# A change to a kernel

A Trainium2 kernel in raw Bass. Each change is traced through the code before it is run; then its result is given, and at the end why.

## The inputs

From the reference program:

~~~python
kernel_name = 'mk_recurrent_d1_jaxref_r4_7fabcd'
_drawn_inputs = setup_inputs
def setup_inputs(seed: int=0):
    np.random.seed(seed)
    _w = jnp.asarray
    def _L0_attn_setup():
        import jax, jax.numpy as jnp
        import numpy as np
        B, S, D = (4, 512, 256)
        SCALE = 1.0 / np.sqrt(D)
        key = jax.random.key(seed)
        k1, k2, k3 = jax.random.split(key, 3)
        x = jax.random.normal(k1, (B, S, D), dtype=jnp.float32)
        bound = 1.0 / np.sqrt(D)
        W_qk = jax.random.uniform(k2, (D, D), minval=-bound, maxval=bound, dtype=jnp.float32)
        W_v = jax.random.uniform(k3, (D, D), minval=-bound, maxval=bound, dtype=jnp.float32)
        alibi_slope = jnp.full((1,), 0.5, dtype=jnp.float32)
        return {'x': x, 'W_qk': W_qk, 'W_v': W_v, 'alibi_slope': alibi_slope}
    _L0_attn_in = _L0_attn_setup()
    def _L0_ffn_setup():
        import math
        import jax, jax.numpy as jnp
        import numpy as np
        B, S, D, F, E = (8, 512, 256, 1024, 8)
        CAPACITY_FACTOR = 1.0
        key = jax.random.key(seed)
        k1, k2, k3, k4 = jax.random.split(key, 4)
        x = jax.random.normal(k1, (B, S, D), dtype=jnp.float32)
        Wr = jax.random.normal(k2, (D, E), dtype=jnp.float32) * (1.0 / math.sqrt(D))
        W1 = jax.random.normal(k3, (E, D, F), dtype=jnp.float32) * (1.0 / math.sqrt(D))
        W2 = jax.random.normal(k4, (E, F, D), dtype=jnp.float32) * (1.0 / math.sqrt(F))
        return {'x': x, 'Wr': Wr, 'W1': W1, 'W2': W2}
    _L0_ffn_in = _L0_ffn_setup()
    _d = {'L0_attn_x': _L0_attn_in['x'], 'L0_attn_W_qk': _L0_attn_in['W_qk'], 'L0_attn_W_v': _L0_attn_in['W_v'], 'L0_attn_alibi_slope': _L0_attn_in['alibi_slope'], 'L0_ffn_Wr': _L0_ffn_in['Wr'], 'L0_ffn_W1': _L0_ffn_in['W1'], 'L0_ffn_W2': _L0_ffn_in['W2']}
    _x0 = _d['L0_attn_x']
    _d['L0_attn_x'] = jax.random.normal(jax.random.fold_in(jax.random.key(seed), 1), (2, 2048, 256), dtype=_x0.dtype)
    del _x0
    return _d
def setup_inputs(seed=0):
    import zlib
    import numpy as np
    out = dict(_drawn_inputs(seed))
    spreads = {}
    factors = {'L0_attn_W_qk': 3.262}
    for name, (base, spread) in spreads.items():
        noise = np.random.default_rng([zlib.crc32(name.encode()), seed]).standard_normal(out[name].shape)
        drawn = base * np.exp(spread * noise) if base else spread * noise
        out[name] = jnp.asarray(drawn.astype(out[name].dtype))
    for name, factor in factors.items():
        out[name] = (out[name] * factor).astype(out[name].dtype)
    return out
~~~

## The kernel

This version passes the check below. Parts that the changes do not touch are left out, as marked.

~~~python
from contextlib import ExitStack
import concourse.bass as bass
from concourse import mybir
P = 128
B, S, D = 2, 2048, 256
E, F = 8, 1024
T = B * S
CAP = T // E
KD = D // P
NT = S // P
TILES = B * NT
GT = 4
GTOK = GT * P
NG = NT // GT
GROUPS = B * NG
NF = F // P
SJ = CAP // P
ROW = D + 8
PCOL, TCOL = 0, 1
NOWHERE = float(1 << 20)
PIECE = 512
WCOLS = KD * F
PIECES = WCOLS // PIECE
X_UP = 2.0 ** 2
ACC_DOWN = 2.0 ** -8 / X_UP
W_TOP = 14
E_TOP = 4
UNDO = 2.0 ** 8
SM_SCALE = 2.0 ** -4
P_UP = 2.0 ** 14
VCOLS = D + 2
EPS = 1e-5
HALVED = 6
PICK, SPLIT, QRY, VAL = -2, -1, 0, KD
RANK = HALVED
UNITS = HALVED + 1
LATE = GROUPS - 1
REST = TILES - GT
HB = 4
NX = 3
LEAD = 2
SPLIT_AT = {1: (0, 1), 2: (2,), 3: (3,), 4: (4,), 5: (5,), 6: (6, 7)}
MAX_AT = {2: (0, 1), 3: (2, 3), 4: (4, 5), 5: (6, 7)}
# ... lines 44 to 47 left out
ALU = mybir.AluOpType
ACT = mybir.ActivationFunctionType
AX = mybir.AxisListType
def chunks(t):
    return t % NT // GT + 1 if 0 <= t < TILES else 0
def chunk_no(t, c):
    return sum(chunks(k) for k in range(t)) + c
def chunk_blocks(t, c):
    return GT if c < chunks(t) - 1 else t % GT + 1
def key_slot(b, g):
    return g if g else b * NG
def coming(t):
    return chunks(t + 1) if t + 1 != REST else 0
def left(t):
    return chunks(t - 1) if t != REST else 0
def layer_kernel(nc, x, w_qk, w_v, slope, w_r, w_e, out, slots, rows, tops, gates):
    with ExitStack() as ctx:
        def sb(name, shape, dt=F32):
            return ctx.enter_context(nc.sbuf_tensor(name, shape, dt))
        def sem(name):
            return ctx.enter_context(nc.semaphore(name))
        ident = sb("ident", [P, P])
        before = sb("before", [P, P], F16)
# ... lines 71 to 73 left out
        bias = sb("bias", [P, S])
        slope_c = sb("slope_c", [P, 1])
# ... lines 76 to 86 left out
        bias_mul = sb("bias_mul", [P, 1])
        value_mul = sb("value_mul", [P, 1])
        logit_mul = sb("logit_mul", [P, 1])
# ... lines 90 to 109 left out
        xT = sb("xT", [P, NG + 1, GT, 2 * KD, P], F16)
        v_h = sb("v_h", [P, NG + 1, GT, VCOLS], F16)
        even = sb("even", [P, 4 * KD])
        v_l = sb("v_l", [P, NG + 1, GT, D], F16)
        qT_h = [sb(f"qT_h{k}", [P, KD, GTOK], F16) for k in range(2)]
        qT_l = [sb(f"qT_l{k}", [P, KD, GTOK], F16) for k in range(2)]
        logits = sb("logits", [P, GT, E])
        lmax = sb("lmax", [P, GT])
        below = sb("below", [P, GT, E])
        lexp = sb("lexp", [P, GT, E])
        lsum = sb("lsum", [P, GT])
        key = sb("key", [P, GT, E])
        kmax = sb("kmax", [P, GT])
# ... lines 123 to 169 left out
        bank = [ctx.enter_context(nc.psum_tensor(f"bank{k}", [P, 512], F32)) for k in range(8)]
# ... lines 171 to 177 left out
        slope_in = sem("slope_in")
# ... lines 179 to 199 left out
        bias_made = sem("bias_made")
        masked = sem("masked")
        small_scaled = sem("small_scaled")
# ... lines 203 to 205 left out
        bias_raw = sem("bias_raw")
# ... lines 207 to 215 left out
        xn_lo = sem("xn_lo")
# ... lines 217 to 220 left out
        bias_rest = sem("bias_rest")
        xn_rest = sem("xn_rest")
        below_made = sem("below_made")
# ... lines 224 to 268 left out
        def score_bank(t, n):
            return aux[n % 2] if t == REST else sc_ps[n % 2]
        def least(t):
            return cmin[:, t % 2, 0:1] if chunks(t) == 1 else rmin[:, t % 2:t % 2 + 1]
        def steps(t):
            return range(max(coming(t), chunks(t), left(t)))
        def last_step(t, c):
            return c == len(steps(t)) - 1
        def units_after(t, c):
            g, j = t // GT + 1, t % GT
            first, last = c == 0, last_step(t, c)
            early = {0: [(1, QRY), (1, QRY + 1), (0, PICK)], 1: [(1, VAL), (1, VAL + 1), (0, RANK)],
                     2: [(1, VAL + 2), (1, VAL + 3)], 3: [(1, PICK)] * last, 4: [(1, RANK)] * first}.get(t, [])
            if g >= LATE or t < GT:
                mine = []
            elif j == 0:
                mine = [QRY, QRY + 1] * last
            else:
                mine = [[VAL, VAL + 1], [VAL + 2, VAL + 3], [RANK]][j - 1] * (last if t % NT == GT - 1 else first)
            later = [(n, SPLIT) for n in SPLIT_TILE if (t, c) == (SPLIT_TILE[n], 0 if n == NG + 2 else len(steps(t)) - 1)]
            end = {REST - 8: [SPLIT] * first,
                   REST - 5: [VAL, VAL + 1] * last,
                   REST - 4: [VAL + 2, VAL + 3] * first + [RANK] * last,
                   REST - 2: [QRY, QRY + 1] * last}.get(t, [])
            return early + [(g, n) for n in mine] + later + [(LATE, n) for n in end]
        SPLIT_TILE = {2: 2, 3: 6, 4: 10, 5: 13, 6: 15}
        STATS_TILE = {0: 2, 4: 3, 8: 4, 11: 5, 13: 6, 14: 7}
        FIRST_MAX, FIRST_SCALE, FIRST_SPLIT = (8, 8, 9, 9, 10, 10, 11, 11), 12, (13, 13, 13, 14, 14, 14, 15, 15)
        SECOND_MAX = (23, 24, 25, 25, 25, 26, 26, 27)
        SECOND_LOAD = 16
        FIRST_ROWS = REST - 2
        in_order = [(0, n) for n in range(RANK)]
        in_order += [(g, n) for t in range(REST) for c in steps(t) for g, n in units_after(t, c) if n >= QRY]
        in_halves = [(g, n) for g, n in in_order if n < RANK]
        def unit_no(g, n):
            return in_order.index((g, n))
        def half_no(g, n):
            return in_halves.index((g, n))
        def part(n, t, c):
            return [k for k in range(n) if k * len(steps(t)) // n == c]
        def share(tiles, t, c):
            at = [q for q in range(2 * PIECES) if tiles[q] == t]
            return [at[k] for k in part(len(at), t, c)]
        def piece(q):
            return q // PIECES, slice(q % PIECES * PIECE, (q % PIECES + 1) * PIECE)
        def parts(g):
            step = {0: 1, 1: 2}.get(g, GT)
            return [slice(j, j + step) for j in range(0, GT, step)]
        def parts_to(g, j):
            return {0: j + 1, 1: GT + 1 + j // 2}.get(g, GT + 1 + g)
        def turned_to(g):
            return ((g - 2) // NX + 1) * GT * 16
        def apart(eng):
            eng.sem_inc(passed, 1)
        @block.sync
        def _(sp):
# ... lines 325 to 327 left out
            sp.dma_start(slope_c[:, :], slope.rearrange("(o n) -> o n", o=1).partition_broadcast(P)
                         ).then_inc(slope_in, 16)
            def spread(e):
                sp.wait_ge(w_maxed, e + 1)
                sp.dma_start(tops[e, 0:2 * P].rearrange("(p m) -> p m", m=2), wmax[:, :]).then_inc(w_put, 16)
                sp.wait_ge(w_put, e * 16 + 16)
                sp.dma_start(wall[:, :], tops[e, 0:2 * P].partition_broadcast(P)).then_inc(w_spread, 16)
            def turn(g):
                at = key_slot(g // NG, g % NG)
                if g > NG:
                    sp.wait_ge(score_full, chunk_no(NT, 0))
                for j in range(GT):
                    sp.wait_ge(xn_lo, parts_to(g, j))
                    sp.dma_start_transpose(xT[:, at, j, :, :], halves[g % NX][:, j, :]).then_inc(xT_in[g % NX], 16)
            def group_out(g):
                k, n = g % 2, (g // 2 + 1) * 16
                sp.wait_ge(x_in[k], n)
                sp.dma_start(out_g[g], xg[k][:, :, :]).then_inc(out_first[k], 16)
                sp.dma_start(rows_g[g][:, :, 0:D], xg[k][:, :, :]).then_inc(rows_x[k], 16)
            def group_in(g):
                k, n = g % 2, (g // 2 + 1) * 16
                sp.wait_ge(xn_made, parts_to(g, GT - 1))
                if g == 1:
                    sp.wait_ge(xn_rest, 1)
                sp.wait_ge(out_first[k], n)
                sp.wait_ge(rows_x[k], n)
                sp.dma_start(xg[k][:, :, :], x_g[g + 2]).then_inc(x_in[k], 16)
            def group_s(g):
                sp.wait_ge(s_made, g * GT + GT)
                sp.dma_start(rows_g[g][:, :, D:2 * D], so[g % 2][:, :, :]).then_inc(rows_s[g % 2], 16)
            def next_rows(e):
                k = e % 2
                if e >= 2:
                    sp.wait_ge(h_full, (e - 1) * NF)
                    sp.wait_ge(idx_made, e - 1)
                sp.dma_start(enote[k][:, :, :], slots_e[e][:, :, D:ROW]).then_inc(enote_in[k], 16)
                sp.dma_start_transpose(xeT[k][:, :, :], slots_r[e]).then_inc(xeT_in[k], 16)
            def next_weights(e):
                k = e % 2
                sp.wait_ge(w_lo, (e - 1) * 2 * PIECES)
                sp.dma_start(wraw[k][:, :, :], w_k[e]).then_inc(w_in[k], 16)
# ... lines 369 to 401 left out
            def gates_out(e):
                sp.wait_ge(gate_made, (e + 1) * SJ + 2 * SJ)
                sp.dma_start(gates_e[e], gate[:, :, :]).then_inc(gates_put, 16)
# ... lines 405 to 421 left out
        def _(pool):
            g_ = nc.gpsimd
            count = [0]
            def step(ins):
                count[0] += 1
                ins.then_inc(pool_step, 1)
            def settle():
                pool.wait_ge(pool_step, count[0])
# ... lines 430 to 451 left out
            g_.iota(bias[:, :], pattern=[[1, S]], base=P - S, channel_multiplier=-1,
                    allow_small_or_imprecise_dtypes=True).then_inc(bias_raw, 1)
            def inverse(g):
                k = g % 2
                pool.wait_ge(var_made, g + 1)
                if g:
                    pool.wait_ge(rstd_made, g)
                step(g_.tensor_tensor(rec[:, :], var[k][:, :], power[:, :], ALU.pow))
                settle()
                step(g_.tensor_tensor(sq[:, :], rec[:, :], rec[:, :], ALU.mult))
                settle()
                step(g_.tensor_tensor(sqv[:, :], sq[:, :], var[k][:, :], ALU.mult))
                settle()
                step(g_.tensor_scalar(newton[:, :], sqv[:, :], -0.5, 1.5, ALU.mult, ALU.add))
                settle()
                g_.tensor_tensor(rstd[k][:, :], newton[:, :], rec[:, :], ALU.mult).then_inc(rstd_made, 1)
            def normed(g):
                pool.wait_ge(rstd_made, g + 1)
                pool.wait_ge(xn_lo, parts_to(g - 1, GT - 1))
                for j in range(GT):
                    last = g_.tensor_scalar(xn[:, j, :], xg[g % 2][:, j, :], mv[g % 2][:, j, 0:1],
                                            rstd[g % 2][:, j:j + 1], ALU.subtract, ALU.mult)
                last.then_inc(xn_made, 1)
            def route(g):
                pool.wait_ge(aux_read, unit_no(g, RANK) + 1)
                step(g_.tensor_tensor(place[:, :, :], counts[:, 0:GT, :],
                                      taken[:, :].unsqueeze(1).to_broadcast([P, GT, E]), ALU.add))
# ... lines 479 to 491 left out
                step(g_.tensor_scalar(keep[:, :], room[:, :], 0.0, None, ALU.is_lt))
                settle()
                step(g_.tensor_tensor(kept[:, :], far[:, :], keep[:, :], ALU.mult))
                settle()
                g_.tensor_scalar(slot_idx[g % NX][:, :], kept[:, :], NOWHERE, None, ALU.add).then_inc(slot_made, 1)
            inverse(0)
            inverse(1)
            pool.wait_ge(bias_made, 1)
            g_.affine_select(out=bias[:, S - P:S], in_=bias[:, S - P:S], compare_op=ALU.is_ge, fill=-3e38,
                             base=0, pattern=[[-1, P]], channel_multiplier=1).then_inc(masked, 1)
            pool.wait_ge(rstd_made, 2)
            pool.wait_ge(xn_lo, parts_to(0, GT - 1))
            g_.tensor_scalar(xn[:, GT - 1, :], xg[1][:, GT - 1, :], mv[1][:, GT - 1, 0:1], rstd[1][:, GT - 1:GT],
                             ALU.subtract, ALU.mult).then_inc(xn_rest, 1)
            g_.tensor_scalar(bias[:, 0:S - GTOK], bias[:, 0:S - GTOK], slope_c[:, 0:1], bias_mul[:, 0:1],
                             ALU.mult, ALU.mult).then_inc(bias_rest, 1)
            pool.sem_inc(gate_made, 2 * SJ)
            pool.sem_inc(done_made, SJ)
            pool.sem_inc(put_over, 1)
            for g in range(GROUPS):
                k = g % NX
                if g == 0:
# ... lines 514 to 518 left out
                if g == NG:
                    for n in (NG + 2, NG + 3):
                        inverse(n)
                        normed(n)
                pool.wait_ge(xn_lo, parts_to(g, GT - 1))
                if g >= NX:
                    pool.wait_ge(slots_out[k], g // NX * GT * 16)
# ... lines 526 to 537 left out
            def fetch(e, k, j):
                g_.indirect_dma_start(
                    back[k][j][:, :], None, rows[:, :],
                    bass.IndirectOffsetOnAxis(ap=get_idx[k][:, j:j + 1], axis=0)).then_inc(back_in[j], 16)
# ... lines 542 to 550 left out
            def put(e, k, j):
                pool.wait_ge(done_made, e * SJ + j + 1 + SJ)
                apart(pool)
                g_.indirect_dma_start(
                    out[:, :], bass.IndirectOffsetOnAxis(ap=put_idx[k][:, j:j + 1], axis=0),
                    back[k][j][:, 0:D], None, bounds_check=REST * P - 1, oob_is_err=False
                    ).then_inc(out_put[j], 16)
            def put_landed(e):
                for j in range(SJ):
                    pool.wait_ge(out_put[j], e * 16 + 16)
                pool.sem_inc(put_over, 1)
# ... lines 562 to 597 left out
        def _(dve):
            v = nc.vector
            count = [0]
            def step(ins):
                count[0] += 1
                ins.then_inc(dve_step, 1)
                dve.wait_ge(dve_step, count[0])
            def norm_stats(g, tiles):
                k = g % 2
                if 0 in tiles:
                    dve.wait_ge(x_in[k], (g // 2 + 1) * 16)
                for j in tiles:
                    last = v.bn_stats(stats[:, j, :], xg[k][:, j, :])
                if tiles:
                    step(last)
            def norm_var(g):
                if g >= 2:
                    dve.wait_ge(xn_made, parts_to(g - 2, GT - 1))
                    if g == 3:
                        dve.wait_ge(xn_rest, 1)
                for j in range(GT):
                    last = v.bn_aggr(mv[g % 2][:, j, :], stats[:, j, :])
                step(last)
                v.tensor_scalar(var[g % 2][:, :], mv[g % 2][:, :, 1], EPS, None, ALU.add).then_inc(var_made, 1)
            def normed(g, j):
                dve.wait_ge(rstd_made, g + 1)
                if g:
                    dve.wait_ge(xn_hi, parts_to(g - 1, GT - 1))
                k = g % 2
                last = v.tensor_scalar(xn[:, j, :], xg[k][:, j, :], mv[k][:, j, 0:1], rstd[k][:, j:j + 1],
                                       ALU.subtract, ALU.mult)
                if g == 0 or j:
                    last.then_inc(xn_made, 1)
            def split(g):
                k = g % NX
                if g >= NX:
                    dve.wait_ge(slots_out[k], g // NX * GT * 16)
                    if g - NX < 2:
                        dve.wait_ge(x_turned, (g - NX) * 2 + 2)
                    else:
                        dve.wait_ge(xT_in[k], turned_to(g - NX))
                for j in parts(g):
                    dve.wait_ge(xn_hi, parts_to(g, j.start))
                    v.scalar_tensor_tensor(xn_l[k][:, j, :], xn[:, j, :], X_UP, xn_h[k][:, j, :],
                                           ALU.mult, ALU.subtract).then_inc(xn_lo, 1)
            def rear(g):
                dve.wait_ge(x_turned, 2 * g + 2)
                v.tensor_copy(xT[:, g, 2:4, :, :].rearrange("p j k t -> p (j k t)"), x_ps[1][:, :]
                              ).then_inc(xT_rear, 1)
# ... lines 647 to 653 left out
            def scales(top, exp, up, dn, bits=W_TOP):
                step(v.tensor_scalar(exp, top, 2.0 ** -100, None, ALU.max))
                step(v.tensor_scalar(exp.bitcast(I32), exp.bitcast(I32), 0x7F800000, None, ALU.bitwise_and))
                step(v.tensor_scalar(up.bitcast(I32), exp.bitcast(I32), float((2 * 127 + bits) << 23), -1.0,
                                     ALU.subtract, ALU.mult))
                step(v.tensor_scalar(dn.bitcast(I32), exp.bitcast(I32), float(bits << 23), None, ALU.subtract))
# ... lines 660 to 662 left out
            step(v.tensor_reduce(small_row[:, :], small_turn, AX.X, ALU.max))
            v.tensor_copy(small_rep[:, :], small_row[:, 0:1].to_broadcast([3, P])).then_inc(small_repeated, 1)
            for j in range(GT):
                normed(0, j)
            dve.wait_ge(small_spread, 1)
            scales(small_back, small_exp[:, :], small_up[:, :], small_dn[:, :])
            v.tensor_scalar(bias_mul[:, :], small_up[:, 0:1], X_UP / (SM_SCALE * UNDO), None, ALU.mult
                            ).then_inc(small_scaled, 1)
            def query_weights():
                dve.wait_ge(small_hi, 1)
                v.scalar_tensor_tensor(wqk_l[:, :, :], wsmall[:, 0], small_up[:, 0:1], wqk_h[:, :, :],
                                       ALU.mult, ALU.subtract).then_inc(ready, 1)
            def value_weights():
                dve.wait_ge(small_hi, 2)
                v.scalar_tensor_tensor(wvr_l[:, :, D:D + E], wsmall[:, 2, :, 0:E], small_up[:, 2:3],
                                       wvr_h[:, :, D:D + E], ALU.mult, ALU.subtract)
                for k in range(KD):
                    dve.wait_ge(small_hi, 3 + k)
                    last = v.scalar_tensor_tensor(wvr_l[:, k, 0:D], tr_ps[k][:, 0:D], small_up[:, 1:2],
                                                  wvr_h[:, k, 0:D], ALU.mult, ALU.subtract)
                last.then_inc(values_ready, 1)
            def bias_table():
                dve.wait_ge(bias_raw, 1)
                dve.wait_ge(slope_in, 16)
                v.tensor_scalar(bias[:, S - GTOK:S], bias[:, S - GTOK:S], slope_c[:, 0:1], bias_mul[:, 0:1], ALU.mult,
                                ALU.mult).then_inc(bias_made, 1)
            def unit(g, n):
                if n == SPLIT:
                    split(g)
                    return
                if n == PICK:
                    choose(g)
                    return
                u = unit_no(g, n)
                a, at = aux[u % 2], key_slot(g // NG, g % NG)
                if n < HALVED:
                    dve.wait_ge(hi_made, half_no(g, n) + 1)
                if n < VAL:
                    v.scalar_tensor_tensor(qT_l[g % 2][:, n - QRY, :], a[:, :], ACC_DOWN, qT_h[g % 2][:, n - QRY, :],
                                           ALU.mult, ALU.subtract).then_inc(aux_read, 1)
                elif n < RANK:
                    j = n - VAL
                    v.scalar_tensor_tensor(v_l[:, at, j, :], a[:, 0:D], ACC_DOWN, v_h[:, at, j, 0:D],
                                           ALU.mult, ALU.subtract).then_inc(aux_read, 1)
                    if j == GT - 1 and g >= 2:
                        choose(g)
                else:
                    dve.wait_ge(aux_full, u + 1)
                    v.tensor_copy(counts[:, :, :], a[:, 0:(GT + 1) * E].rearrange("p (j e) -> p j e", e=E)
                                  ).then_inc(aux_read, 1)
            def choose(g):
                dve.wait_ge(logits_made, g * GT + GT)
                if g:
                    dve.wait_ge(slot_made, g)
                step(v.tensor_reduce(lmax[:, :], logits[:, :, :], AX.X, ALU.max))
                v.tensor_tensor(below[:, :, :], logits[:, :, :], lmax[:, :].unsqueeze(2).to_broadcast([P, GT, E]),
                                ALU.subtract).then_inc(below_made, 1)
                dve.wait_ge(below_made, g + 1)
                step(v.scalar_tensor_tensor(key[:, :, :], below[:, :, :], 0.0, ranks[:, :, :],
                                            ALU.is_equal, ALU.mult))
                step(v.tensor_reduce(kmax[:, :], key[:, :, :], AX.X, ALU.max))
                v.tensor_tensor(chosen[:, :, :], key[:, :, :], kmax[:, :].unsqueeze(2).to_broadcast([P, GT, E]),
# ... lines 725 to 728 left out
                v.reciprocal(note[g % NX][:, :, PCOL], lsum[:, :]).then_inc(prob_set, 1)
            def score(t, c):
                n, w, k = chunk_no(t, c), chunk_blocks(t, c) * P, t % 2
                lo = S - P - t % NT * P + c * GTOK
                dve.wait_ge(score_full, n + 1)
                if (t, c) == (GT, 0):
                    dve.wait_ge(bias_rest, 1)
                last = v.tensor_tensor_reduce(sc[:, k, c * GTOK:c * GTOK + w], score_bank(t, n)[:, 0:w],
                                              bias[:, lo:lo + w], score_mul[:, 0:1], 3e38, ALU.add, ALU.min,
                                              cmin[:, k, c:c + 1])
                last.then_inc(score_read, 1)
                if c == chunks(t) - 1:
                    dve.wait_ge(score_read, n + 1)
                    if c:
                        v.tensor_reduce(rmin[:, k:k + 1], cmin[:, k, 0:c + 1], AX.X, ALU.min
                                        ).then_inc(least_made, 1)
                    else:
                        dve.sem_inc(least_made, 1)
            def low(t, c):
                n, w = chunk_no(t, c), chunk_blocks(t, c) * P
                cols = slice(c * GTOK, c * GTOK + w)
                dve.wait_ge(pT_hi, n + 1)
                v.scalar_tensor_tensor(pT_l[:, t % 2, cols], tr_ps[n % 2][:, 0:w], P_UP, pT_h[:, t % 2, cols],
                                       ALU.mult, ALU.subtract).then_inc(pT_lo, 1)
            def finish(t):
                k, g = t % 2, t // GT
                dve.wait_ge(pv_full, t + 1)
                step(v.reciprocal(rinv[:, k:k + 1], pv_ps[k][:, D:D + 1]))
                if t >= REST + 2:
                    j = t - REST
                    v.scalar_tensor_tensor(last_s[:, j, :], pv_ps[k][:, 0:D], rinv[:, k:k + 1], last_g[:, j, :],
                                           ALU.mult, ALU.mult).then_inc(s_made, 1)
                    dve.wait_ge(s_made, t + 1)
                    dve.wait_ge(last_x, 16)
                    v.tensor_tensor(last_s[:, j, :], last_s[:, j, :], last_in[:, j, :], ALU.add).then_inc(mixed_dve, 1)
                    return
                if t % GT == 0 and g >= 2:
                    dve.wait_ge(rows_s[g % 2], g // 2 * 16)
                v.tensor_scalar(so[g % 2][:, t % GT, :], pv_ps[k][:, 0:D], rinv[:, k:k + 1], value_mul[:, 0:1],
                                ALU.mult, ALU.mult).then_inc(s_made, 1)
            def largest(buf, q):
                m, cols = piece(q)
                last = v.tensor_reduce(pmax[:, m, q % PIECES:q % PIECES + 1], buf[:, m, cols], AX.X, ALU.max,
                                       apply_absolute_value=True)
                if q == 2 * PIECES - 1:
                    step(last)
                    v.tensor_reduce(wmax[:, :], pmax[:, :, :], AX.X, ALU.max).then_inc(w_maxed, 1)
            def repeat_top(e):
                dve.wait_ge(w_turned, e - 1)
                step(v.tensor_reduce(wrow[:, :], w_turn, AX.X, ALU.max))
                v.tensor_copy(wrep[:, :], wrow[:, 0:1].to_broadcast([2, P])).then_inc(w_repeated, 1)
            def scale(e, k):
                if e < 2:
                    dve.wait_ge(w_spread, e * 16 + 16)
                    step(v.tensor_reduce(wtop[:, :], wall[:, :].rearrange("p (q m) -> p m q", m=2), AX.X, ALU.max))
                    scales(wtop[:, :], wexp[:, :], wup[k][:, :], wdn[:, :], E_TOP)
                else:
                    dve.wait_ge(w_told, e - 1)
                    scales(w_back, wexp[:, :], wup[k][:, :], wdn[:, :], E_TOP)
                v.tensor_scalar(ymul[k][:, :], wdn[:, 0:1], wdn[:, 1:2], 1.0 / X_UP, ALU.mult, ALU.mult
                                ).then_inc(w_scaled, 1)
            def split_low(buf, e, k, q):
                m, cols = piece(q)
                dve.wait_ge(w_hi, e * 2 * PIECES + q + 1)
                v.scalar_tensor_tensor(w_l[k][:, m, cols], buf[:, m, cols], wup[k][:, m:m + 1], w_h[k][:, m, cols],
                                       ALU.mult, ALU.subtract).then_inc(w_lo, 1)
            def take_rows(e):
                k = e % 2
                dve.wait_ge(enote_in[k], e // 2 * 16 + 16)
                dve.wait_ge(w_scaled, e + 1)
                if e:
                    dve.wait_ge(put_over, e)
                v.tensor_scalar(pk[k][:, :], enote[k][:, :, PCOL], ymul[k][:, 0:1], None, ALU.mult)
                v.tensor_scalar(get_idx[k][:, :], enote[k][:, :, TCOL], float(REST * P - 1), None, ALU.min)
                v.tensor_copy(put_idx[k][:, :], enote[k][:, :, TCOL]).then_inc(idx_made, 1)
            def hidden(m, f):
                dve.wait_ge(h_hi, m + 1)
                v.scalar_tensor_tensor(hid_l[:, f % HB, :], sc_ps[f % 2][:, :], 0.0, hid_h[:, f % HB, :],
                                       ALU.max, ALU.subtract).then_inc(h_lo, 1)
            split(0)
            query_weights()
            rear(0)
            norm_stats(1, range(1, GT))
            norm_var(1)
            unit(0, QRY)
            bias_table()
            v.tensor_scalar(score_mul[:, :], small_dn[:, 0:1], -SM_SCALE * UNDO / X_UP, None, ALU.mult)
            v.tensor_scalar(value_mul[:, :], small_dn[:, 1:2], UNDO, None, ALU.mult)
            step(v.tensor_scalar(logit_mul[:, :], small_dn[:, 2:3], 1.0 / X_UP, None, ALU.mult))
            unit(0, QRY + 1)
            for j in range(GT - 1):
                normed(1, j)
            value_weights()
            split(1)
            dve.wait_ge(masked, 1)
            score(0, 0)
            unit(0, VAL)
            rear(1)
            for n in range(VAL + 1, RANK):
                unit(0, n)
            def tile(t):
                for c in steps(t):
                    if c < coming(t):
                        score(t + 1, c)
                    if c < chunks(t):
                        low(t, c)
                    if c == left(t) - 1:
                        finish(t - 1)
                    for g, n in units_after(t, c):
                        unit(g, n)
                    between(t, c)
            def between(t, c):
                if t in STATS_TILE:
# ... lines 842 to 890 left out
        def _(act):
            a_ = nc.scalar
            act.dma_start(xg[0][:, :, :], x_g[0]).then_inc(x_in[0], 16)
            act.dma_start(xg[1][:, :, :], x_g[1]).then_inc(x_in[1], 16)
            act.wait_ge(consts_made, 1)
            act.wait_ge(small_in, 48)
            act.dma_start(slots.rearrange("(k p) r -> p k r", p=P),
                          empty[:, :].unsqueeze(1).to_broadcast([P, T // P, ROW])).then_inc(slots_empty, 16)
            def split(g):
                k = g % NX
                if g >= NX:
                    act.wait_ge(slots_out[k], g // NX * GT * 16)
                    if g - NX < 2:
                        act.wait_ge(x_turned, (g - NX) * 2 + 2)
                    else:
                        act.wait_ge(xT_in[k], turned_to(g - NX))
                for j in parts(g):
                    act.wait_ge(xn_made, parts_to(g, j.start))
                    if g == 1 and j.stop == GT:
                        act.wait_ge(xn_rest, 1)
                    a_.activation(xn_h[k][:, j, :], xn[:, j, :], ACT.Copy, scale=X_UP).then_inc(xn_hi, 1)
            def chance(g):
                act.wait_ge(below_made, g + 1)
                a_.activation(lexp[:, :, :], below[:, :, :], ACT.Exp).then_inc(lexp_made, 1)
            def unit(g, n):
                if n == RANK:
                    return
                if n == SPLIT:
                    split(g)
                    return
                if n == PICK:
                    chance(g)
                    return
                u = unit_no(g, n)
                a, at = aux[u % 2], key_slot(g // NG, g % NG)
                act.wait_ge(aux_full, u + 1)
                if n < VAL:
                    a_.activation(qT_h[g % 2][:, n - QRY, :], a[:, :], ACT.Copy, scale=ACC_DOWN).then_inc(hi_made, 1)
                else:
                    if g and n == VAL:
                        act.wait_ge(below_made, g)
                    a_.activation(logits[:, n - VAL, :], a[:, D:D + E], ACT.Copy, scale=logit_mul[:, 0:1]
                                  ).then_inc(logits_made, 1)
                    a_.activation(v_h[:, at, n - VAL, 0:D], a[:, 0:D], ACT.Copy, scale=ACC_DOWN).then_inc(hi_made, 1)
                    if n == RANK - 1 and g >= 2:
                        chance(g)
            def probs(t, cs):
                k = t % 2
                act.wait_ge(least_made, t + 1)
                for c in cs:
                    cols = slice(c * GTOK, c * GTOK + chunk_blocks(t, c) * P)
                    a_.activation(sc[:, k, cols], sc[:, k, cols], ACT.Exp, bias=least(t), scale=-1.0
                                  ).then_inc(exp_made, 1)
            def high(t, c):
                n, w = chunk_no(t, c), chunk_blocks(t, c) * P
                act.wait_ge(turned, n + 1)
                a_.activation(pT_h[:, t % 2, c * GTOK:c * GTOK + w], tr_ps[n % 2][:, 0:w], ACT.Copy, scale=P_UP
                              ).then_inc(pT_hi, 1)
            def split_high(buf, e, k, q):
                m, cols = piece(q)
                act.wait_ge(w_scaled, e + 1)
                a_.activation(w_h[k][:, m, cols], buf[:, m, cols], ACT.Copy, scale=wup[k][:, m:m + 1]
                              ).then_inc(w_hi, 1)
            def hidden(m, f):
                act.wait_ge(h_full, m + 1)
                a_.activation(hid_h[:, f % HB, :], sc_ps[f % 2][:, :], ACT.Relu).then_inc(h_hi, 1)
            def small_highs():
                act.wait_ge(small_scaled, 1)
                a_.activation(wqk_h[:, :, :], wsmall[:, 0], ACT.Copy, scale=small_up[:, 0:1]).then_inc(small_hi, 1)
                front(0)
                a_.activation(wvr_h[:, :, D:D + E], wsmall[:, 2, :, 0:E], ACT.Copy, scale=small_up[:, 2:3]
                              ).then_inc(small_hi, 1)
                for k in range(KD):
                    act.wait_ge(wv_turned, k + 1)
                    a_.activation(wvr_h[:, k, 0:D], tr_ps[k][:, 0:D], ACT.Copy, scale=small_up[:, 1:2]
                                  ).then_inc(small_hi, 1)
            def front(g):
                act.wait_ge(x_turned, 2 * g + 1)
                a_.activation(xT[:, g, 0:2, :, :].rearrange("p j k t -> p (j k t)"), x_ps[0][:, :], ACT.Copy
                              ).then_inc(xT_front, 1)
            split(0)
            small_highs()
            unit(0, QRY)
            unit(0, QRY + 1)
            split(1)
            unit(0, VAL)
            probs(0, range(1))
            front(1)
            for n in range(VAL + 1, RANK):
                unit(0, n)
            def tile(t):
                for c in steps(t):
                    if c < chunks(t):
                        high(t, c)
                    if (t, c) == (REST, 1):
                        a_.activation(warm[:, 3:4], empty[:, 0:1], ACT.Exp)
                    ahead = min(coming(t), 2) if last_step(t, c) and (c or t % GT != 1) else 0
                    if ahead:
                        probs(t + 1, range(ahead))
                    for g, n in units_after(t, c):
                        unit(g, n)
                    for q in share(FIRST_SPLIT, t, c):
                        split_high(raw, 0, 0, q)
                if ahead < coming(t):
                    probs(t + 1, range(ahead, coming(t)))
            for t in range(REST):
                tile(t)
            act.wait_ge(consts_made, 1)
            a_.activation(warm[:, 0:1], empty[:, 0:1], ACT.Silu)
            for f in range(LEAD):
# ... lines 1001 to 1027 left out
        def _(pe):
            def product(ps, a_h, a_l, b_h, b_l, first, last, shared=False):
                pe.matmul(ps, a_h, b_h, start=first, stop=False, skip_group_check=shared)
                pe.matmul(ps, a_h, b_l, start=False, stop=False, skip_group_check=shared)
                return pe.matmul(ps, a_l, b_h, start=False, stop=last, skip_group_check=shared)
            def unit(g, n):
                if n < QRY:
                    return
                u = unit_no(g, n)
                a, at = aux[u % 2], key_slot(g // NG, g % NG)
                if u >= 2:
                    pe.wait_ge(aux_read, u - 1)
                if n == (VAL if g == LATE else QRY):
                    if g < 2:
                        pe.wait_ge(xT_front, g + 1)
                        pe.wait_ge(xT_rear, g + 1)
                    else:
                        pe.wait_ge(xT_in[g % NX], turned_to(g))
                    if g == 0:
                        pe.wait_ge(ready, 1)
                if n < VAL:
                    cols = slice((n - QRY) * P, (n - QRY + 1) * P)
                    for d in range(KD):
                        last = product(a[:, :], wqk_h[:, d, cols], wqk_l[:, d, cols],
                                       xT[:, at, :, d, :], xT[:, at, :, KD + d, :], d == 0, d == KD - 1)
                elif n < RANK:
                    if u == VAL:
                        pe.wait_ge(values_ready, 1)
                    j = n - VAL
                    for d in range(KD):
                        last = product(a[:, 0:D + E], xT[:, at, j, d, :], xT[:, at, j, KD + d, :],
                                       wvr_h[:, d, :], wvr_l[:, d, :], d == 0, d == KD - 1)
                else:
                    pe.wait_ge(chosen_made, g + 1)
                    pe.matmul(a[:, 0:GT * E], before[:, :], chosen[:, :, :], start=True, stop=False,
                              skip_group_check=True)
                    for j in range(GT - 1):
                        pe.matmul(a[:, (j + 1) * E:GT * E], ones[:, :],
                                  chosen[:, j:j + 1, :].to_broadcast([P, GT - 1 - j, E]),
                                  start=False, stop=False, skip_group_check=True)
                    for j in range(GT):
                        last = pe.matmul(a[:, GT * E:GT * E + E], ones[:, :], chosen[:, j, :], start=False,
                                         stop=j == GT - 1, skip_group_check=True)
                last.then_inc(aux_full, 1)
            def score(t, c):
                n, m, w, g = chunk_no(t, c), chunk_blocks(t, c), chunk_blocks(t, c) * P, t // GT
                at = key_slot(t // NT, c)
                if c == 0 and t % GT == 0:
                    pe.wait_ge(aux_read, unit_no(g, VAL - 1) + 1)
                if n >= 2:
                    pe.wait_ge(score_read, n - 1)
                rows_ = slice(t % GT * P, (t % GT + 1) * P)
                for d in range(KD):
                    last = product(score_bank(t, n)[:, 0:w], qT_h[g % 2][:, d, rows_], qT_l[g % 2][:, d, rows_],
                                   xT[:, at, 0:m, d, :], xT[:, at, 0:m, KD + d, :], d == 0, d == KD - 1)
                last.then_inc(score_full, 1)
            def turn(t, c):
                n = chunk_no(t, c)
                pe.wait_ge(exp_made, n + 1)
                if n >= 2:
                    pe.wait_ge(pT_lo, n - 1)
                for q in range(chunk_blocks(t, c)):
                    col = c * GTOK + q * P
                    last = pe.transpose(tr_ps[n % 2][:, q * P:(q + 1) * P], sc[:, t % 2, col:col + P], ident[:, :])
                last.then_inc(turned, 1)
# ... lines 1093 to 1109 left out
            def up(e, f, k, first=False):
                if f == 0:
                    pe.wait_ge(w_lo, e * 2 * PIECES + PIECES)
                    pe.wait_ge(xeT_in[k], e // 2 * 16 + 16)
                if not first:
                    pe.wait_ge(h_lo, e * NF + f - 1)
                for d in range(KD):
                    cols = slice(d * F + f * P, d * F + (f + 1) * P)
                    last = product(sc_ps[f % 2][:, :], w_h[k][:, 0, cols], w_l[k][:, 0, cols],
                                   xeT[k][:, d, :], xeT[k][:, KD + d, :], d == 0, d == KD - 1)
                last.then_inc(h_full, 1)
# ... lines 1121 to 1132 left out
            def warm_up(n):
                for _ in range(n):
                    pe.matmul(sc_ps[0][:, :], ones[:, :], before[:, :].unsqueeze(1).to_broadcast([P, 4, P]),
                              start=True, stop=True)
            def turn_x(g, h):
                if g:
                    pe.wait_ge(xT_rear if h else xT_front, 1)
                for j in range(2 * h, 2 * h + 2):
                    pe.wait_ge(xn_lo, parts_to(g, j))
                    for b in range(2 * KD):
                        at = (j % 2 * 2 * KD + b) * P
                        last = pe.transpose(x_ps[h][:, at:at + P], halves[g][:, j, b * P:(b + 1) * P], ident_h[:, :])
                last.then_inc(x_turned, 1)
# ... lines 1146 to 1156 left out
            pe.transpose(small_back, small_rep[:, :], ident[0:3, 0:3]).then_inc(small_spread, 1)
            warm_up(6)
            turn_x(0, 0)
            turn_x(0, 1)
            unit(0, QRY)
            unit(0, QRY + 1)
            score(0, 0)
            unit(0, VAL)
            turn_x(1, 0)
            unit(0, VAL + 1)
            turn_x(1, 1)
            unit(0, VAL + 2)
            unit(0, VAL + 3)
            def tile(t):
                for c in steps(t):
                    if c < coming(t):
                        score(t + 1, c)
                    if c < left(t):
                        values(t - 1, c)
                    if c < chunks(t):
                        turn(t, c)
                    for g, n in units_after(t, c):
                        unit(g, n)
# ... lines 1180 to 1223 left out
def kernel(**inputs):
# ... lines 1225 to 1227 left out
    def plain(name):
        return np.ascontiguousarray(np.asarray(inputs[name]))
# ... lines 1230 to 1237 left out
    args = [nc.dram_tensor(n, a.shape, mybir.dt.from_np(a.dtype), kind="ExternalInput").ap()
            for n, a in arrays.items()]
    args.append(nc.dram_tensor("out_0", (T, D), F32, kind="ExternalOutput").ap())
    args.append(nc.dram_tensor("slots", (T, ROW), F32).ap())
    args.append(nc.dram_tensor("rows", (REST * P, 2 * D), F32).ap())
    args.append(nc.dram_tensor("tops", (E + 1, 3 * P), F32).ap())
    args.append(nc.dram_tensor("gates", (T, D), F32).ap())
# ... lines 1245 to 1248 left out
~~~

## The check

Each version is built for the chip and then run in the instruction-level simulator with its race detector on. The run must end, and the outputs must be finite and agree with the reference within bounds. A version can fail by a data race, a semaphore race, a deadlock, NaN or inf, wrong values, a read of memory that it has not written, or a refusal by the build. The simulator fills memory that was never written with NaN and refuses most reads of bytes that still belong to an earlier tile. The race detector takes semaphore waits and drains, with what follows from them, as order. Queue order serves between TensorE's matmuls and transposes, except in the row-tile case below; on another engine it does not order a compute instruction's write after an earlier compute instruction's read, whatever the distance. It also counts as data races, when nothing orders them, two engines on one PSUM bank and 32-partition quadrant, reads included; two matmuls from different row tiles of one tiling mode into one bank and quadrant; and two Pool instructions in which different Q7 cores both read or both write the same 16 partitions, the cores being counted from each operand's start partition. A wait on an engine's compute instruction covers its earlier compute instructions. Most reads of SBUF or PSUM bytes last written under another tensor's name are refused, padding included.

## Change 1, to the kernel above

~~~diff
--- before.py
+++ after.py
@@ -277,25 +277,25 @@
         def units_after(t, c):
             g, j = t // GT + 1, t % GT
             first, last = c == 0, last_step(t, c)
-            early = {0: [(1, QRY), (1, QRY + 1), (0, PICK)], 1: [(1, VAL), (1, VAL + 1), (0, RANK)],
-                     2: [(1, VAL + 2), (1, VAL + 3)], 3: [(1, PICK)] * last, 4: [(1, RANK)] * first}.get(t, [])
+            early = {0: [(1, QRY), (1, QRY + 1)], 1: [(1, VAL), (1, VAL + 1), (0, PICK)],
+                     2: [(0, RANK), (1, VAL + 2), (1, VAL + 3)], 3: [(1, PICK)] * last, 4: [(1, RANK)] * first}.get(t, [])
             if g >= LATE or t < GT:
                 mine = []
             elif j == 0:
                 mine = [QRY, QRY + 1] * last
             else:
-                mine = [[VAL, VAL + 1], [VAL + 2, VAL + 3], [RANK]][j - 1] * (last if t % NT == GT - 1 else first)
-            later = [(n, SPLIT) for n in SPLIT_TILE if (t, c) == (SPLIT_TILE[n], 0 if n == NG + 2 else len(steps(t)) - 1)]
+                mine = [[VAL, VAL + 1], [VAL + 2, VAL + 3], [RANK]][j - 1] * (first if t % NT > GT and j == GT - 1 else last)
+            later = [(n, SPLIT) for n in SPLIT_TILE if (t, c) == (SPLIT_TILE[n], 1 if chunks(t) == GT else len(steps(t)) - 1)]
             end = {REST - 8: [SPLIT] * first,
                    REST - 5: [VAL, VAL + 1] * last,
                    REST - 4: [VAL + 2, VAL + 3] * first + [RANK] * last,
                    REST - 2: [QRY, QRY + 1] * last}.get(t, [])
             return early + [(g, n) for n in mine] + later + [(LATE, n) for n in end]
         SPLIT_TILE = {2: 2, 3: 6, 4: 10, 5: 13, 6: 15}
-        STATS_TILE = {0: 2, 4: 3, 8: 4, 11: 5, 13: 6, 14: 7}
-        FIRST_MAX, FIRST_SCALE, FIRST_SPLIT = (8, 8, 9, 9, 10, 10, 11, 11), 12, (13, 13, 13, 14, 14, 14, 15, 15)
-        SECOND_MAX = (23, 24, 25, 25, 25, 26, 26, 27)
-        SECOND_LOAD = 16
+        STATS_TILE = {4: 3, 8: 4, 11: 5, 13: 6, 14: 7}
+        FIRST_MAX, FIRST_SCALE, FIRST_SPLIT = (8, 8, 9, 9, 9, 10, 11, 11), 12, (13, 13, 13, 14, 15, 20, 21, 22)
+        SECOND_MAX = (25, 25, 26, 26, 26, 27, 27, 27)
+        SECOND_LOAD = 23
         FIRST_ROWS = REST - 2
         in_order = [(0, n) for n in range(RANK)]
         in_order += [(g, n) for t in range(REST) for c in steps(t) for g, n in units_after(t, c) if n >= QRY]
@@ -305,7 +305,11 @@
         def half_no(g, n):
             return in_halves.index((g, n))
         def part(n, t, c):
-            return [k for k in range(n) if k * len(steps(t)) // n == c]
+            tight = len(steps(t)) - (3 if coming(t) > chunks(t) else 2)
+            calm = [s for s in steps(t) if s != tight]
+            return [k for k in range(n) if calm[k * len(calm) // n] == c]
+        def ahead_of_low(t, c):
+            return 0 < c == chunks(t) < coming(t)
         def share(tiles, t, c):
             at = [q for q in range(2 * PIECES) if tiles[q] == t]
             return [at[k] for k in part(len(at), t, c)]
@@ -465,6 +469,9 @@
                 step(g_.tensor_scalar(newton[:, :], sqv[:, :], -0.5, 1.5, ALU.mult, ALU.add))
                 settle()
                 g_.tensor_tensor(rstd[k][:, :], newton[:, :], rec[:, :], ALU.mult).then_inc(rstd_made, 1)
+            def slope_bias(cols):
+                return g_.tensor_scalar(bias[:, cols], bias[:, cols], slope_c[:, 0:1], bias_mul[:, 0:1],
+                                        ALU.mult, ALU.mult)
             def normed(g):
                 pool.wait_ge(rstd_made, g + 1)
                 pool.wait_ge(xn_lo, parts_to(g - 1, GT - 1))
@@ -495,16 +502,20 @@
                 settle()
                 g_.tensor_scalar(slot_idx[g % NX][:, :], kept[:, :], NOWHERE, None, ALU.add).then_inc(slot_made, 1)
             inverse(0)
-            inverse(1)
+            pool.wait_ge(small_scaled, 1)
+            pool.wait_ge(slope_in, 16)
+            pool.wait_ge(bias_raw, 1)
+            slope_bias(slice(S - GTOK, S)).then_inc(bias_made, 1)
             pool.wait_ge(bias_made, 1)
             g_.affine_select(out=bias[:, S - P:S], in_=bias[:, S - P:S], compare_op=ALU.is_ge, fill=-3e38,
                              base=0, pattern=[[-1, P]], channel_multiplier=1).then_inc(masked, 1)
+            inverse(1)
             pool.wait_ge(rstd_made, 2)
             pool.wait_ge(xn_lo, parts_to(0, GT - 1))
             g_.tensor_scalar(xn[:, GT - 1, :], xg[1][:, GT - 1, :], mv[1][:, GT - 1, 0:1], rstd[1][:, GT - 1:GT],
                              ALU.subtract, ALU.mult).then_inc(xn_rest, 1)
-            g_.tensor_scalar(bias[:, 0:S - GTOK], bias[:, 0:S - GTOK], slope_c[:, 0:1], bias_mul[:, 0:1],
-                             ALU.mult, ALU.mult).then_inc(bias_rest, 1)
+            pool.wait_ge(xn_lo, parts_to(1, GT - 1))
+            slope_bias(slice(0, S - GTOK)).then_inc(bias_rest, 1)
             pool.sem_inc(gate_made, 2 * SJ)
             pool.sem_inc(done_made, SJ)
             pool.sem_inc(put_over, 1)
@@ -637,6 +648,9 @@
                     else:
                         dve.wait_ge(xT_in[k], turned_to(g - NX))
                 for j in parts(g):
+                    if g == 1 and j.start:
+                        dve.wait_ge(masked, 1)
+                        score(0, 0)
                     dve.wait_ge(xn_hi, parts_to(g, j.start))
                     v.scalar_tensor_tensor(xn_l[k][:, j, :], xn[:, j, :], X_UP, xn_h[k][:, j, :],
                                            ALU.mult, ALU.subtract).then_inc(xn_lo, 1)
@@ -681,11 +695,6 @@
                     last = v.scalar_tensor_tensor(wvr_l[:, k, 0:D], tr_ps[k][:, 0:D], small_up[:, 1:2],
                                                   wvr_h[:, k, 0:D], ALU.mult, ALU.subtract)
                 last.then_inc(values_ready, 1)
-            def bias_table():
-                dve.wait_ge(bias_raw, 1)
-                dve.wait_ge(slope_in, 16)
-                v.tensor_scalar(bias[:, S - GTOK:S], bias[:, S - GTOK:S], slope_c[:, 0:1], bias_mul[:, 0:1], ALU.mult,
-                                ALU.mult).then_inc(bias_made, 1)
             def unit(g, n):
                 if n == SPLIT:
                     split(g)
@@ -695,11 +704,15 @@
                     return
                 u = unit_no(g, n)
                 a, at = aux[u % 2], key_slot(g // NG, g % NG)
+                if g == 1 and n < VAL:
+                    norm_stats(2, range(2 * n, 2 * n + 2))
                 if n < HALVED:
                     dve.wait_ge(hi_made, half_no(g, n) + 1)
                 if n < VAL:
                     v.scalar_tensor_tensor(qT_l[g % 2][:, n - QRY, :], a[:, :], ACC_DOWN, qT_h[g % 2][:, n - QRY, :],
                                            ALU.mult, ALU.subtract).then_inc(aux_read, 1)
+                    if (g, n) == (1, VAL - 1):
+                        norm_var(2)
                 elif n < RANK:
                     j = n - VAL
                     v.scalar_tensor_tensor(v_l[:, at, j, :], a[:, 0:D], ACC_DOWN, v_h[:, at, j, 0:D],
@@ -810,29 +823,28 @@
             rear(0)
             norm_stats(1, range(1, GT))
             norm_var(1)
-            unit(0, QRY)
-            bias_table()
             v.tensor_scalar(score_mul[:, :], small_dn[:, 0:1], -SM_SCALE * UNDO / X_UP, None, ALU.mult)
             v.tensor_scalar(value_mul[:, :], small_dn[:, 1:2], UNDO, None, ALU.mult)
             step(v.tensor_scalar(logit_mul[:, :], small_dn[:, 2:3], 1.0 / X_UP, None, ALU.mult))
+            unit(0, QRY)
+            value_weights()
             unit(0, QRY + 1)
             for j in range(GT - 1):
                 normed(1, j)
-            value_weights()
             split(1)
-            dve.wait_ge(masked, 1)
-            score(0, 0)
             unit(0, VAL)
             rear(1)
             for n in range(VAL + 1, RANK):
                 unit(0, n)
             def tile(t):
                 for c in steps(t):
-                    if c < coming(t):
+                    if c < coming(t) and not ahead_of_low(t, c):
                         score(t + 1, c)
+                    if ahead_of_low(t, c + 1):
+                        score(t + 1, c + 1)
                     if c < chunks(t):
                         low(t, c)
-                    if c == left(t) - 1:
+                    if last_step(t, c) and left(t):
                         finish(t - 1)
                     for g, n in units_after(t, c):
                         unit(g, n)
@@ -972,8 +984,8 @@
             small_highs()
             unit(0, QRY)
             unit(0, QRY + 1)
+            unit(0, VAL)
             split(1)
-            unit(0, VAL)
             probs(0, range(1))
             front(1)
             for n in range(VAL + 1, RANK):
@@ -1160,8 +1172,8 @@
             turn_x(0, 1)
             unit(0, QRY)
             unit(0, QRY + 1)
+            unit(0, VAL)
             score(0, 0)
-            unit(0, VAL)
             turn_x(1, 0)
             unit(0, VAL + 1)
             turn_x(1, 1)
~~~

### Trace

1. The hunks, in order.
 - `units_after`, `early`: (0, PICK) moves from tile 0 to the end of tile 1, and (0, RANK) from tile 1 to the front of tile 2. This touches `logits`, `below`, `chosen`, the `aux` banks, `below_made`, `hi_made`, `logits_made` and `slot_made`.
 - `mine`, `later`: steps change for VAL and SPLIT of later groups. Constants: `STATS_TILE` loses key 0; `FIRST_MAX`, `FIRST_SPLIT`, `SECOND_MAX` and `SECOND_LOAD` change.
 - `part` skips a "tight" step; `ahead_of_low` is new.
 - Pool: `slope_bias` is new, and the last 512 columns of `bias` are scaled on Pool before `inverse(1)`. The rest of `bias` waits for `xn_lo` 6.
 - DVE `split(1)`: `score(0, 0)` runs between its two halves. `bias_table` is removed.
 - DVE `unit`: `norm_stats(2, ...)` and `norm_var(2)` sit inside the query units of group 1.
 - DVE prologue: scalars and `value_weights` come earlier. In `tile`, the order of score, low and finish changes.
 - ACT: `unit(0, VAL)` goes before `split(1)`. PE: `unit(0, VAL)` goes before `score(0, 0)`.

2. Pool bias. The removed `bias_table` carried waits on `bias_raw` 1 and `slope_in` 16; Pool now holds both, plus `small_scaled` 1 for `bias_mul`. `affine_select` still waits on `bias_made` 1, and DVE waits on `masked` 1 before `score(0, 0)`. Could `small_scaled` depend on something later on Pool? DVE reaches it after `normed(0, j)`, which needs `rstd_made` 1 from `inverse(0)`, issued before the new waits, and after `small_spread` from PE. No cycle follows. Tiles 0 to 3 use lo = 1920 - 128t, so at least 1536 = S - GTOK, which is the part already scaled. `bias_rest` still guards (4, 0).

3. Do `inverse(1)` and DVE wait on each other? `inverse(1)` needs `var_made` 2 from `norm_var(1)`, which DVE issues before `normed(1, j)` waits for `rstd_made` 2. `bias_rest` waits for `xn_lo` = parts_to(1, 3) = 6, given by the second half of `split(1)`. That half needs `xn_hi` 6 from ACT, which needs `xn_made` 6 and `xn_rest`; Pool issues `xn_rest` before the new wait. Closed.

4. The prologue across PE, ACT and DVE. PE `unit(0, VAL)` has u = 2 and waits for `aux_read` 1 and `values_ready` 1. DVE gives `aux_read` 1 in `unit(0, QRY)` and then runs `value_weights`, which needs `small_hi` 4 from ACT's `small_highs`, issued before ACT's units. PE `score(0, 0)` needs `aux_read` 2 from DVE `unit(0, QRY + 1)`, ahead of `split(1)`. DVE then waits for `score_full` 1 inside `split(1)`, and PE has nothing in between that needs the second half. ACT `unit(0, VAL)` reads `logit_mul`: its `aux_full` 3 follows `values_ready`, which follows the waited step on `logit_mul`. `score_mul` precedes that same waited step. The prologue completes.

5. Group 2 statistics. `unit(1, 0)` does stats 0 and 1 with `x_in[0]` at 32; `unit(1, 1)` does stats 2 and 3, then `norm_var(2)`, giving `var_made` 3. `group_in(0)` feeds the load once `xn_made` is 4 and the two stores of `xg[0]` have landed. The earlier read of `stats` by `norm_var(1)` is covered by its `step`. Key 0 has gone from `STATS_TILE`, so the printed lines give one increment for group 2. The body of `between` is left out.

6. Unit order through tile 0. `in_order` begins (0,0) to (0,5), then (1,0), (1,1). DVE and ACT run (1, QRY) and (1, QRY + 1) in tile 0; `hi_made` reaches 8. Nothing named PICK runs in tile 0 any more, so `choose(0)` has not been issued, and `below_made` is still 0.

7. Tile 1, c = 0, with the list `[(1, VAL), (1, VAL + 1), (0, PICK)]`. What does ACT need for (1, VAL)? After `aux_full`, the branch for n >= VAL runs `if g and n == VAL:` `act.wait_ge(below_made, g)`. With g = 1 that is `below_made` at least 1. The wait protects `logits`, since `choose(0)` must have read group 0's logits before group 1 overwrites them.

8. Who raises `below_made`? Only `choose(g)` on DVE, through `ALU.subtract).then_inc(below_made, 1)`. `choose(0)` is reached through `if n == PICK`; the other call, `if j == GT - 1 and g >= 2`, excludes groups 0 and 1. So the single increment for group 0 is at (0, PICK), third in DVE's list for tile 1.

9. Can DVE get there? Its first entry is `unit(1, VAL)`. n = 2 is below HALVED = 6, so it runs `dve.wait_ge(hi_made, half_no(g, n) + 1)`. (1, 2) has index 8 in `in_halves`, so the wait is for 9. The ninth increment of `hi_made` is ACT's `v_h` activation for (1, VAL), behind ACT's wait for `below_made` 1. ACT waits for DVE's third entry while DVE waits at its first for ACT. Each stream is in order, so neither passes. In the old list (0, PICK) ended tile 0, ahead of (1, VAL), and raised `below_made` first.

10. Could an earlier event avert it? `probs(2, ...)` on ACT for tile 1: t % GT is 1 and c is 0, so `ahead` is 0 and it comes after the units; it raises nothing here. Before its units DVE passes `score(2, 0)`, `low(1, 0)` and `finish(0)`, none of which touches `below_made`. No `sem_inc` on `below_made` is printed, and the next `choose` in order is this same PICK.

11. Remaining places. `part`: len 1 gives tight -1 and calm [0]; len 4 at t = 16 gives tight 2 and calm [0, 1, 3]; every k lands once. `mine`: (2, RANK) at t = 7, first step, follows `choose(2)` at t = 6. `later`: split(6) at (15, 1) needs the group 3 scatter, which follows RANK at t = 11. `ahead_of_low` at t = 3: `score(4, 0)`, then `score(4, 1)` before `low(3, 0)`, and c = 1 is skipped, so each chunk is scored once. The use of `SECOND_LOAD` is in left-out lines; nothing is claimed of it.

12. Weighing: the prologue moves of steps 2 to 5 close. The wait cycle of steps 7 to 9 stands on every schedule, in tile 1, before any later group matters. No data race was found ahead of it. The forecast is a hang: ACT on `below_made` 1, DVE on `hi_made` 9, with PE and Pool then stalling behind them.

Verdict before the run: it deadlocks (chance of passing: 3 in 100).

### Result

The version deadlocked.

~~~text
DeadlockException: Deadlock detected!
simulate(): machine quiescent with 40 timeline(s) still parked — deadlock:
  core 0 I-1370: parked on SemWait { wait: SyncWait { sync_type: semaphore, id: 160, ant_name: Some("hi_made"), wait_mode: sem_ge_imm, wait_value: Some(9), wait_reg: None }, receive_overhead_ns: 7 }
  core 0 I-2769: parked on SemWait { wait: SyncWait { sync_type: semaphore, id: 164, ant_name: Some("below_made"), wait_mode: sem_ge_imm, wait_value: Some(1), wait_reg: None }, receive_overhead_ns: 8 }
[cut]
~~~

## Trying a fix

Steps 7 to 9 already found this fault. The message's `below_made` 1 is ACT's wait at (1, VAL), and its `hi_made` 9 is DVE's wait at the same unit. The message is cut after these two. `choose(0)` and `chance(0)` must precede (1, VAL), at the front of tile 1.

~~~diff
--- before.py
+++ after.py
@@ -278,5 +278,5 @@
             g, j = t // GT + 1, t % GT
             first, last = c == 0, last_step(t, c)
-            early = {0: [(1, QRY), (1, QRY + 1)], 1: [(1, VAL), (1, VAL + 1), (0, PICK)],
+            early = {0: [(1, QRY), (1, QRY + 1)], 1: [(0, PICK), (1, VAL), (1, VAL + 1)],
                      2: [(0, RANK), (1, VAL + 2), (1, VAL + 3)], 3: [(1, PICK)] * last, 4: [(1, RANK)] * first}.get(t, [])
             if g >= LATE or t < GT:
~~~

DVE now reaches `choose(0)` with `logits_made` already 4 and raises `below_made` to 1; ACT then runs `chance(0)` and passes (1, VAL), so `hi_made` reaches 9. PE skips PICK, so `in_order` and every unit count stay unchanged. (0, RANK) in tile 2 finds group 0 chosen. The wait on group 1's `choose` before (2, VAL) also closes. The remaining risk is a hidden fault in later tiles, where left-out lines use the changed constants. Chance of passing: 82 in 100.

The patched version passed the check.

The pass confirms that the wait cycle is gone; the patched version was not run on a chip. The patch cures it and gives up only the place of `(0, PICK)` behind the two value units; it stays in tile 1. The cause's "must precede" is too strong: with one `logits` buffer only `choose(0)` has to come before ACT's write, not `chance(0)`, which reads `below`. No hunk is proven alone.

## Why change 1 failed

The rule is that when in-order engines walk one work list, an engine may wait at an entry for an increment that only a later entry gives on another engine only if that other engine can reach the later entry without anything that the first engine does behind its wait. Here DVE could not: its wait for `hi_made` 9 at `(1, VAL)`, ahead of `(0, PICK)`, needs ACT's activation behind the wait for `below_made` 1. ACT's wait `act.wait_ge(below_made, g)` guards the single `logits` buffer, and only DVE's `choose` gives that increment. In the passing kernel PICK at the end of tile 0 kept this order.

A chip would hang too (not run): the waits come from the code, and the Trainium skill's page on debugging hangs lists unsatisfiable semaphore waits as a cause.

The trace in hindsight. Steps 7 to 9 decided it, and they hold. Step 8 rests on the printed increments of `below_made`, and the run's parked wait supports it. Step 5 leaves the body of `between` open and step 11 leaves `SECOND_LOAD` open. The deadlock alone tells little about later tiles, but the patched version keeps both changes unaltered, so its pass settles them for this check. The prologue orders of steps 2 to 4 also stand in the patched version.

To carry over. When an entry moves within a work list that several in-order engines walk, check each wait in the entries it now follows: if an entry now ahead of it on another engine needs an increment that only the moved entry gives, the engine that gives it must be able to reach the moved entry without anything behind that wait, directly or through a third engine. If that wait guards buffer reuse, a second slot can relax it by one group.
